# Transformer block with modulated causal linear attention and routed expert feed-forward

A Trainium2 kernel in raw Bass, and a series of changes to it. Each change is traced through the code, then its result is given.

The kernel runs one block on five engine programs that are ordered only by semaphores. Eight groups of four token tiles pass through normalisation, a causal linear attention in 64-token chunks with a running sum in the PSUM bank `ST`, and a routing stage that scatters each token's row into per-expert regions of `sorted_rows`. Then 39 slots of 128 rows are loaded by the sync queue, transposed and multiplied on the tensor engine, passed through GELU on the scalar engine, finished on the vector engine and scattered to the output by the gpsimd queue. Slot rows reuse the attention buffers `v_m[0]` and `q_m[0]` in a ring of six, and `yrow_ready`, `row_in` and `row_out` guard each ring position. The first 17 slots start from tiles known to be full before routing has ended.

## The inputs

The reference program's inputs, by name, type and shape:

~~~text
L0_attn_x: float32 [2, 2048, 128]
L0_attn_w_attn: float32 [128, 384]
L0_attn_w_proj: float32 [128, 128]
L0_ffn_W1: float32 [8, 128, 512]
L0_ffn_W2: float32 [8, 512, 128]
L0_ffn_Wg: float32 [128, 8]
L0_ffn_bg: float32 [8]
L0_c: float32 [2, 128]
L0_wmod: float32 [128, 768]
~~~

## The kernel

This version passes the check below. Parts that the changes do not touch are left out, as marked.

~~~python
from contextlib import ExitStack
import concourse.bass as bass
from concourse import mybir
F32 = mybir.dt.float32
I32 = mybir.dt.int32
ALU = mybir.AluOpType
ACT = mybir.ActivationFunctionType
AX = mybir.AxisListType
B, T, C = 2, 2048, 128
HEADS, HD = 16, 8
E, HID = 8, 512
P = 128
NT = B * T // P
GT = 4
HEAD, TAIL = slice(0, 2 * GT), slice(2 * GT, NT)
FIRST, LAST = (0, 1), (2, 3)
G = NT // GT
L = 64
HC = HID // P
SLOT_TILES = NT + E - 1
EXPERT_TILES = NT + 1
REGION = EXPERT_TILES * P
CHUNKS = GT * P // L
QUADS = 4
ROW = 3 * C + 8
NO_TOKEN = 8192
RING = 6
WBUFS = 3
ROUNDS = -(-SLOT_TILES // RING)
EARLY = GT * (G - 2) - (E - 1)
OPEN = -(-EARLY // RING)
CLOSING = 3
TURN_AT, LOGITS_AT, RANK_AT, SCATTER_AT = 4, 5, 6, 6
EPS = 1e-5
DEN_EPS = 1e-6
MOD_MIN = 0.25
def wait_ge(eng, sem, value):
    if not isinstance(value, int) or value > 0:
        eng.wait_ge(sem, value)
class Count:
    def __init__(self, eng, sem, before=0):
        self.eng, self.sem, self.before, self.n = eng, sem, before, 0
    def link(self, *instructions):
        for ins in instructions:
            if ins is not None:
                self.n += 1
                ins.then_inc(self.sem, 1)
        self.eng.wait_ge(self.sem, self.before + self.n)
def build(nc, x, w_attn, w_proj, w1, w2, wg, bg, c, wmod, out):
    sorted_rows = nc.dram_tensor("sorted_rows", ((E * EXPERT_TILES + 1) * P, ROW), F32, kind="Internal").ap()
    with ExitStack() as ctx:
        def sb(name, shape, dt=F32):
            return ctx.enter_context(nc.sbuf_tensor(name, shape, dt))
        def sem(name):
            return ctx.enter_context(nc.semaphore(name))
# ... lines 56 to 71 left out
        ca1_col = sb("ca1_col", [P, B])
        mod_bc = sb("mod_bc", [P, B, 4, C])
        gate_a = sb("gate_a", [P, B, 2, C])
        gate_s = sb("gate_s", [P, B, 2, C])
        ident = sb("ident", [P, P])
        ones = sb("ones", [P, P])
        zeros = sb("zeros", [P, ROW])
        upper = sb("upper", [P, P])
        block = sb("block", [P, P])
        block_b = sb("block_b", [P, B, P])
        quad_head = sb("quad_head", [P, QUADS])
        causal = sb("causal", [P, QUADS, L])
        iota_tok = sb("iota_tok", [1, E, NT])
        iota_tile = sb("iota_tile", [1, ROUNDS * RING, E])
        prefer = sb("prefer", [P, GT, E])
        stats = sb("stats", [P, NT, 6])
        mean = sb("mean", [P, NT])
        var = sb("var", [P, NT])
        diff = sb("diff", [P, NT])
# ... lines 91 to 105 left out
        q_m = [sb(f"q_m{n}", [P, QUADS, GT * P]) for n in range(2)]
        k_n = [sb(f"k_n{n}", [P, CHUNKS, C]) for n in range(2)]
        v_n = [sb(f"v_n{n}", [P, CHUNKS, L]) for n in range(2)]
        v_m = [sb(f"v_m{n}", [P, CHUNKS, 2, C]) for n in range(2)]
        z_t = [sb(f"z_t{n}", [P, GT * P]) for n in range(2)]
        qz = sb("qz", [P, GT * P])
        den = sb("den", [P, GT * HEADS])
        den_inv = sb("den_inv", [P, GT * HEADS])
        rden = [sb(f"rden{n}", [P, GT * P]) for n in range(2)]
        probs = sb("probs", [P, 2, B, QUADS, QUADS * L])
        state = sb("state", [P, 2, B, C])
        y_n = sb("y_n", [P, 2, B, P])
        h2_t = sb("h2_t", [P, GT * P])
        logit = sb("logit", [P, GT, E])
        best = sb("best", [P, GT])
        onehot = sb("onehot", [P, GT, E])
        counts = sb("counts", [P, E, GT + 1])
        carry = sb("carry", [P, E, GT + 1])
        place = sb("place", [P, E, GT + 1])
        pick_row = sb("pick_row", [P, GT, E])
# ... lines 126 to 145 left out
        done_e = sb("done_e", [1, E + 1])
        done_step = sb("done_step", [1, E])
        done_first = sb("done_first", [1, 1])
        gelu_warm = sb("gelu_warm", [P, 1])
        flat_v = [v_m[n][:].rearrange("p n a c -> p (n a c)") for n in range(2)]
        gelu = [flat_v[1][:, n * HID:(n + 1) * HID].rearrange("p (k c) -> p k c", k=HC) for n in range(2)]
        flat_q = [q_m[n][:].rearrange("p a t -> p (a t)") for n in range(2)]
        y_row = [flat_q[0][:, n * C:(n + 1) * C] for n in range(RING)]
        slot_row = [flat_v[0][:, n * ROW:(n + 1) * ROW] for n in range(RING - 1)] + [flat_q[0][:, RING * C:RING * C + ROW]]
        y_gated, h_col = ([flat_q[1][:, (2 * i + n) * P:(2 * i + n + 1) * P] for n in range(2)]
                          for i in range(2))
        w1_cur = [k_q[0][:, n, :] for n in range(WBUFS)]
        w2_cur = [k_q[1][:, n, :].rearrange("p (k c) -> p k c", k=HC) for n in range(WBUFS)]
        slot_token = [sb(f"slot_token{n}", [P, 1], I32) for n in range(RING)]
        bank = [ctx.enter_context(nc.psum_tensor(f"bank{n}", [P, 512], F32)) for n in range(8)]
        F0, F1, F2, S0, S1, ST, Y0, Y1 = bank
        score_bank, y_bank = [S0, S1], [Y0, Y1]
        turn_bank, up_bank, down_bank = [F1, F2], [S0, S1], [Y0, Y1, ST]
        LOGIT, RANK, TOTAL = (F0[:, i * GT * E:(i + 1) * GT * E] for i in range(3))
        x_in = [sem(f"x_in{g}") for g in range(G)]
# ... lines 166 to 182 left out
        var2_ready, guess2_ready, norm2_ready, centred, plain_ready = (
            sem(n) for n in ("var2_ready", "guess2_ready", "norm2_ready", "centred", "plain_ready"))
        h2_ready, h2t_mm, h2t_ready, logit_mm, onehot_ready, rank_mm, slots_ready = (
            sem(n) for n in ("h2_ready", "h2t_mm", "h2t_ready", "logit_mm", "onehot_ready", "rank_mm",
                             "slots_ready"))
        scattered = [sem(f"scattered{n}") for n in range(2)]
        early_rows, early_codes, rows_ready, codes_ready = (
            sem(n) for n in ("early_rows", "early_codes", "rows_ready", "codes_ready"))
        tails_ready, closed, gate_rows = sem("tails_ready"), sem("closed"), sem("gate_rows")
        row_in = [sem(f"row_in{n}") for n in range(RING)]
        row_mm, col_ready, w1c_ready, w2c_ready, up_mm, gelu_ready, down_mm, gated_ready, yrow_ready = (
            sem(n) for n in ("row_mm", "col_ready", "w1c_ready", "w2c_ready", "up_mm", "gelu_ready", "down_mm",
                             "gated_ready", "yrow_ready"))
        row_out = [sem(f"row_out{n}") for n in range(RING)]
        def close_runs(eng, queue_experts):
            for e in queue_experts:
                row = eng.value_load(tail_i[0:1, e:e + 1], min_val=e * REGION, max_val=e * REGION + NT * P)
                eng.dma_start(sorted_rows[bass.ds(row, P)], zeros[:]).then_inc(closed, 16)
        x_v = x.rearrange("b (g s p) c -> b g p s c", s=2, p=P)
        out_rows = out.rearrange("b t c -> (b t) c")
# ... lines 203 to 205 left out
        def _(sp):
            with nc.allow_non_contiguous_dma(reason="256 values of c, by column"):
                sp.dma_start(c_col[:], c.rearrange("b c -> c b")).then_inc(c_in, 16)
            sp.dma_start(wmod_sb[:], wmod).then_inc(wmod_in, 16)
            for g in range(G):
                for b in range(B):
                    sp.dma_start(x_all[:, GT * g + 2 * b:GT * g + 2 * b + 2, :], x_v[b, g]).then_inc(x_in[g], 16)
            sp.dma_start(w1_all[:], w1.rearrange("e d h -> d e h")).then_inc(w1_in, 16)
            sp.dma_start(w2_all[:], w2.rearrange("e (k p) d -> p e k d", p=P)).then_inc(w2_in, 16)
            def load(n, ring):
                tile = sp.value_load(t_row_i[0:1, n:n + 1] if isinstance(n, int) else t_row_i[0:1, bass.ds(n, 1)],
                                     min_val=0, max_val=E * EXPERT_TILES)
                wait_ge(sp, yrow_ready, n - RING + 1)
                sp.dma_start(slot_row[ring], sorted_v[bass.ds(tile, 1)].rearrange("o p c -> p (o c)")
                             ).then_inc(row_in[ring], 16)
            sp.wait_ge(early_rows, 1)
            sp.wait_ge(y_mm, 1 + 4 * (G - 1))
            sp.wait_ge(score_mm, 16 * (G - 1))
            for half in range(2):
                sp.wait_ge(scattered[half], 16 * (GT * (G // 2 - 1) + half))
            for n in range(EARLY - CLOSING - 2):
                load(n, n % RING)
            sp.wait_ge(tails_ready, 1)
            close_runs(sp, range(E // 2))
            for n in range(EARLY - CLOSING - 2, EARLY - CLOSING):
                load(n, n % RING)
            close_runs(sp, range(E // 2, E))
            for n in range(EARLY - CLOSING, EARLY):
                load(n, n % RING)
            sp.wait_ge(rows_ready, 1)
            sp.wait_ge(closed, 16 * E)
            for half in range(2):
                sp.wait_ge(scattered[half], 16 * (NT // 2 + half))
            for n in range(EARLY, RING * OPEN):
                load(n, n % RING)
            with sp.Fori(OPEN, ROUNDS - 1) as k:
                for ring in range(RING):
                    load(RING * k + ring, ring)
            for n in range(RING * (ROUNDS - 1), SLOT_TILES):
                load(n, n % RING)
            for ring in range(RING):
                sp.wait_ge(row_out[ring], 16 * len(range(ring, SLOT_TILES, RING)))
        @blk.gpsimd
        def _(pool):
            chain = Count(pool, pool_chain)
            chain.link(nc.gpsimd.memset(zeros[:], 0.0))
            pool.dma_start(sorted_v[E * EXPERT_TILES], zeros[:]).then_inc(scattered[1], 16)
            chain.link(nc.gpsimd.memset(ident[:], 0.0))
            nc.gpsimd.affine_select(out=ident[:], in_=ident[:], compare_op=ALU.not_equal, fill=1.0, base=0,
# ... lines 255 to 262 left out
            nc.gpsimd.affine_select(out=bl, in_=bl, compare_op=ALU.is_ge, fill=0.0, base=HD - 1,
                                    pattern=[[HD, HEADS], [0, HD]], channel_multiplier=-1).then_inc(masks, 1)
            chain.link(nc.gpsimd.memset(causal[:], 1.0))
            for half in range(2):
                rows = slice(L * half, L * half + L)
                nc.gpsimd.affine_select(out=causal[rows], in_=causal[rows], compare_op=ALU.is_ge, fill=0.0, base=0,
                                        pattern=[[0, QUADS], [1, L]], channel_multiplier=-1).then_inc(masks, 1)
                pool.wait_ge(masks, 2 + half)
            for n in range(2):
# ... lines 272 to 274 left out
            for n in range(2):
                nc.gpsimd.memset(k_n[n][:], 0.0).then_inc(masks, 1)
            for n in range(2):
                chain.link(nc.gpsimd.memset(row_buf[n][:, :, 3 * C:ROW], 0.0))
# ... lines 279 to 320 left out
            def route_root(r):
                pool.wait_ge(var2_ready, r + 1)
                nc.gpsimd.tensor_tensor(guess2[:], var2[:], minus_half[:], ALU.pow).then_inc(guess2_ready, 1)
# ... lines 324 to 334 left out
            def route_scatter(r, par):
                there = r + 1 if isinstance(r, int) else pool.to_reg(r + 1)
                pool.wait_ge(gate_rows, 2)
                pool.wait_ge(slots_ready, there)
                for t in range(GT):
                    pool.indirect_dma_start(sorted_rows,
                                            bass.IndirectOffsetOnAxis(ap=slot_i[par][:, t:t + 1], axis=0),
                                            row_buf[par][:, t, :], None).then_inc(scattered[par], 16)
            def route(r, par):
                route_root(r)
                route_norm(r, par)
                route_scatter(r, par)
# ... lines 347 to 352 left out
            route_scatter(G - 2, 0)
            def rows_out(n, ring):
                ready = n + 1 if isinstance(n, int) else pool.to_reg(n + 1)
                pool.wait_ge(gate_rows, 2)
                pool.wait_ge(yrow_ready, ready)
                pool.indirect_dma_start(out_rows, bass.IndirectOffsetOnAxis(ap=slot_token[ring][:], axis=0),
                                        y_row[ring], None, bounds_check=B * T - 1, oob_is_err=False
                                        ).then_inc(row_out[ring], 16)
            for n in range(RING * OPEN):
                if n == SCATTER_AT:
# ... lines 363 to 370 left out
        def _(act):
            act.dma_start(wqkv[:], w_attn).then_inc(wqkv_in, 16)
            act.dma_start(wproj[:], w_proj).then_inc(wproj_in, 16)
            act.dma_start(wg_sb[:], wg).then_inc(wgate_in, 16)
            act.dma_start(bg_row[:], bg.rearrange("(o e) -> o e", o=1)).then_inc(wgate_in, 16)
            chain = Count(act, act_chain)
# ... lines 377 to 404 left out
            def masked_q(f, par):
                act.wait_ge(q_ready, f + 1)
                for a in range(QUADS):
                    last = nc.scalar.activation(q_m[par][:, a, :], q_t[par][:], ACT.Copy, scale=quad_head[:, a:a + 1])
                last.then_inc(qm_ready, 1)
# ... lines 410 to 434 left out
            def front_rden(f, par):
                act.wait_ge(inv_mm, f + 1)
                nc.scalar.activation(rden[par][:], F2[:], ACT.Copy).then_inc(rden_ready, 1)
            def route_turned(r):
                act.wait_ge(h2t_mm, r + 1)
                nc.scalar.activation(h2_t[:], F0[:], ACT.Copy).then_inc(h2t_ready, 1)
            def step(g, par, chain, front=True, norm=True, route=True):
                f, fpar = g + 1, 1 - par
                if front:
                    front_ht(f)
                    front_exp(f, chain)
                    front_v(f, fpar)
                    front_kn(f, fpar)
                if norm:
                    front_norm(f + 1)
                if route:
                    route_turned(g - 1)
                if front:
                    masked_q(f, fpar)
                    front_rden(f, fpar)
# ... lines 455 to 458 left out
            front_ht(0)
            act.wait_ge(quad_ready, 1)
            front_exp(0, chain)
            act.wait_ge(masks, 9)
# ... lines 463 to 477 left out
            def pick_w1(n, wbuf, code, j):
                wait_ge(act, up_mm, n - WBUFS + 1)
                nc.scalar.activation(w1_cur[wbuf], w1_all[:, bass.ds((code >> (3 * j)) & (E - 1), 1)].rearrange(
                    "p o h -> p (o h)"), ACT.Copy).then_inc(w1c_ready, 1)
            def column(n, par):
                wait_ge(act, up_mm, n - 1)
                act.wait_ge(row_mm, n + 1)
                nc.scalar.activation(h_col[par], turn_bank[par][:, 0:P], ACT.Copy).then_inc(col_ready, 1)
            def hidden(n, par):
                wait_ge(act, down_mm, n - 1)
                act.wait_ge(up_mm, n + 1)
                nc.scalar.activation(gelu[par], up_bank[par][:].rearrange("p (k c) -> p k c", k=HC),
                                     ACT.Gelu_apprx_tanh).then_inc(gelu_ready, 1)
            def load_code(codes, k):
                return act.value_load(codes[0:1, k:k + 1] if isinstance(k, int) else codes[0:1, bass.ds(k, 1)],
                                      min_val=0, max_val=E ** RING - 1)
# ... lines 494 to 501 left out
            for n in range(RING * OPEN):
# ... lines 503 to 509 left out
                else:
# ... lines 511 to 514 left out
                    pick_w1(ahead, ahead % WBUFS, then, ahead % RING)
            def experts(k, edge):
                code = load_code(t_code, k)
                for j in range(RING):
                    n = RING * k + j
                    if not edge or n < SLOT_TILES:
                        hidden(n, j % 2)
                    if not edge or n + 2 < SLOT_TILES:
                        column(n + 2, j % 2)
                    if j == RING - WBUFS and not edge:
                        code = load_code(t_code, k + 1)
                    if not edge or n + WBUFS < SLOT_TILES:
                        pick_w1(n + WBUFS, j % WBUFS, code, (j + WBUFS) % RING)
# ... lines 528 to 531 left out
        def _(dve):
            V = nc.vector
# ... lines 534 to 542 left out
            def newton(rstd, guess, tmp, var, chain):
                chain.link(V.tensor_tensor(tmp, guess, guess, ALU.mult))
                chain.link(V.tensor_tensor(tmp, tmp, var, ALU.mult))
                chain.link(V.tensor_scalar(tmp, tmp, -0.5, 1.5, ALU.mult, ALU.add))
                return V.tensor_tensor(rstd, guess, tmp, ALU.mult)
            def first_spread(groups, tiles):
                for g in groups:
                    dve.wait_ge(x_in[g], 32)
                    for t in range(GT):
                        last = V.bn_stats(stats[:, GT * g + t, :], x_all[:, GT * g + t, :])
                chain.link(last)
                spread(stats[:, tiles, :], mean[:, tiles], diff[:, tiles], var[:, tiles], chain
                       ).then_inc(var_ready, 1)
            def first_rstd(tiles):
                chain.link(newton(rstd[:, tiles], root[:, tiles], diff[:, tiles], var[:, tiles], chain))
                V.scalar_tensor_tensor(out=shift[:, tiles], in0=mean[:, tiles], scalar=-1.0, in1=rstd[:, tiles],
                                       op0=ALU.mult, op1=ALU.mult).then_inc(norm_ready, 1)
# ... lines 560 to 567 left out
            first_spread(range(2), HEAD)
            dve.wait_ge(cols_mm, 1)
            V.tensor_copy(sa_col[:], F1[:, 0:B])
            V.tensor_scalar(ca1_col[:], F1[:, B:2 * B], 1.0, None, ALU.add)
            V.tensor_copy(bg_bc[:], F2[:, 0:E])
            dve.wait_ge(root_ready, 1)
            chain.link(V.reciprocal(root[:, HEAD], root[:, HEAD]))
            first_rstd(HEAD)
            dve.wait_ge(masks, 1)
            V.tensor_copy(block_b[:], block[:].unsqueeze(1).broadcast_to([P, B, P]))
            V.tensor_reduce(quad_head[:], block[:].rearrange("p (q a j) -> p a q j", q=QUADS, a=QUADS)[:, :, :, 0],
                            AX.X, ALU.add).then_inc(quad_ready, 1)
            V.memset(den[:, 0:1], 0.0).then_inc(y_ready, 2)
            V.memset(den[:, 1:2], 0.0).then_inc(x1_ready, 1)
            first_spread(range(2, G), TAIL)
            dve.wait_ge(mod_mm, 1)
            for b in range(B):
                last = V.tensor_copy(mod_bc[:, b].rearrange("p k c -> p (k c)"), [S0, S1][b][:])
                last.then_inc(probs_ready, 1)
            dve.wait_ge(masks, 3)
            def front_elu_q(f, par):
                dve.wait_ge(eq_ready, f + 1)
                V.scalar_tensor_tensor(out=q_t[par][:], in0=F1[:], scalar=0.0, in1=exp_q[:], op0=ALU.max,
                                       op1=ALU.add).then_inc(q_ready, 1)
            def front_elu_k(f, par):
                dve.wait_ge(ek_ready, f + 1)
                V.scalar_tensor_tensor(out=k_t[par][:], in0=F2[:], scalar=0.0, in1=exp_k[:], op0=ALU.max,
                                       op1=ALU.add).then_inc(k_ready, 1)
            def first_z_and_rden(chain):
# ... lines 597 to 601 left out
                chain.link(last)
                V.tensor_tensor(qz[:], z_t[0][:], q_t[0][:], ALU.mult).then_inc(qz_ready, 1)
                rden_and_slots(0, 0, 0, chain, True, False)
            def core_probs(g, s, b, quads=range(QUADS)):
                wait_ge(dve, y_mm, 4 * g + 2 * s - 1)
                for q in quads:
                    dve.wait_ge(score_mm, 16 * g + 8 * s + 4 * b + q + 1)
                    V.tensor_tensor(probs[:, s, b, q, :], score_bank[q % 2][:, 0:QUADS * L],
                                    causal[:].rearrange("p a t -> p (a t)"), ALU.mult).then_inc(probs_ready, 1)
            def core_state(g, u):
                dve.wait_ge(kv_mm, 4 * g + u + 1)
                V.tensor_tensor(state[:, u % 2].rearrange("p b (q h r) -> p (b q) h r", q=QUADS, h=2),
                                ST[:, 0:B * L].rearrange("p (n r) -> p n r", r=2 * HD).unsqueeze(2).broadcast_to(
                                    [P, B * QUADS, 2, 2 * HD]),
                                block_b[:].rearrange("p b (q h r) -> p (b q) h r", q=QUADS, h=2), ALU.mult
                                ).then_inc(state_ready, 1)
            def core_y(g, par, u):
                s, half = u // 2, u % 2
                if u == 0:
                    dve.wait_ge(rden_ready, g + 1)
                dve.wait_ge(y_mm, 4 * g + u + 2)
                r = rden[par][:].rearrange("p (b s h t) -> p b s h t", b=B, s=2, h=2)[:, :, s, half, :]
                V.tensor_tensor(y_n[:, s, :, L * half:L * half + L],
                                y_bank[half][:, 0:2 * L].rearrange("p (b t) -> p b t", b=B), r,
                                ALU.mult).then_inc(y_ready, 1)
            def core_x1(g, par, turn):
# ... lines 628 to 644 left out
            def route_newton(r, chain):
                dve.wait_ge(guess2_ready, r + 1)
                newton(rstd2[:], guess2[:], newton2[:], var2[:], chain).then_inc(norm2_ready, 1)
            def route_modulate(r, par, chain, norm=False):
                if norm:
                    for t in range(GT):
# ... lines 651 to 660 left out
            def z_and_argmax(f, par, r, chain, front, route):
                def scan(b):
                    return V.tensor_tensor_scan(z_t[par][:, 2 * P * b:2 * P * b + 2 * P],
                                                ones[:, 0:1].broadcast_to([P, 2 * P]),
                                                k_t[par][:, 2 * P * b:2 * P * b + 2 * P],
                                                z_t[1 - par][:, 2 * P * b + 2 * P - 1:2 * P * b + 2 * P],
                                                ALU.mult, ALU.add)
# ... lines 668 to 679 left out
                if front:
                    V.tensor_tensor(qz[:], z_t[par][:], q_t[par][:], ALU.mult).then_inc(qz_ready, 1)
                if route:
                    chain.link(a)
# ... lines 684 to 687 left out
            def rden_and_slots(f, r, par, chain, front, route):
# ... lines 689 to 691 left out
                if route:
                    dve.wait_ge(rank_mm, r + 1)
                    a = V.tensor_copy(counts[:, :, 1:GT + 1], TOTAL.rearrange("p (n e) -> p e n", e=E))
                chain.link(a if route else None, b if front else None)
# ... lines 696 to 707 left out
                if front:
                    V.tensor_copy(qz[:].rearrange("p (n j) -> p n j", j=HD),
                                  den_inv[:].unsqueeze(2).broadcast_to([P, GT * HEADS, HD])).then_inc(inv_ready, 1)
                if route:
                    chain.link(a)
# ... lines 713 to 717 left out
            LINKS = 3 + 3 + 1 + 7 + 7
            def step(g, par, turn, chain, front=True, route=True):
                f, fpar = g + 1, 1 - par
                n = chain.n
                core_probs(g, 0, 1, LAST)
                if route:
                    route_stats(g - 1, 1 - par, chain)
                core_y(g, par, 0)
                if not front:
                    early_full(chain)
                    core_state(g, 2)
                    core_probs(g, 1, 0, FIRST)
                if route:
                    route_newton(g - 1, chain)
                if front:
                    front_elu_q(f, fpar)
                    front_elu_k(f, fpar)
                    core_state(g, 2)
                    core_probs(g, 1, 0, FIRST)
                core_probs(g, 1, 0, LAST)
                core_y(g, par, 1)
                if route:
                    route_modulate(g - 1, 1 - par, chain)
                core_probs(g, 1, 1, FIRST)
                if not front:
                    early_table(chain)
                core_probs(g, 1, 1, LAST)
                core_state(g, 3)
                z_and_argmax(f, fpar, g - 1, chain, front, route)
                core_y(g, par, 2)
                if front:
                    core_state(g, 4)
                    core_probs(f, 0, 0, FIRST)
                rden_and_slots(f, g - 1, 1 - par, chain, front, route)
                if front:
                    core_probs(f, 0, 0, LAST)
                core_y(g, par, 3)
                if front:
                    core_state(f, 1)
                    core_probs(f, 0, 1, FIRST)
                else:
                    first_w2()
                core_x1(g, par, turn)
                if front and route:
                    assert chain.n - n == LINKS, chain.n - n
# ... lines 763 to 788 left out
            def early_table(chain):
# ... lines 790 to 802 left out
                chain.link(V.tensor_reduce(code[:, 0:OPEN], digits[:, 0:n].rearrange("o (k r) -> o k r", r=RING), AX.X,
                                           ALU.add))
                V.tensor_copy(early_code[:], code[:, 0:OPEN]).then_inc(early_codes, 1)
            def early_done(chain):
                chain.link(V.tensor_tensor(done_step[:], full_e[:], full_cum[:], ALU.subtract))
                chain.link(V.tensor_scalar(done_step[:], done_step[:], float(EARLY), 0.0, ALU.add, ALU.max))
                chain.link(V.tensor_tensor(done_e[:, 0:E], done_step[:], full_e[:], ALU.min))
                V.tensor_scalar(done_first[:], done_e[:, 0:1], -float(EARLY), None, ALU.add)
                chain.link(V.tensor_tensor(done_step[:], done_e[:, 1:E + 1], done_e[:, 0:E], ALU.subtract))
# ... lines 812 to 821 left out
            def late_table(chain):
# ... lines 823 to 841 left out
                chain.link(V.tensor_reduce(code[:, k:ROUNDS], digits[:, n].rearrange("o (k r) -> o k r", r=RING), AX.X,
                                           ALU.add))
                V.tensor_copy(t_code[:, k:ROUNDS], code[:, k:ROUNDS]).then_inc(codes_ready, 1)
            def load_code(codes, k):
                return dve.value_load(codes[0:1, k:k + 1] if isinstance(k, int) else codes[0:1, bass.ds(k, 1)],
                                      min_val=0, max_val=E ** RING - 1)
            def pick_w2(n, wbuf, code, j):
                wait_ge(dve, down_mm, n - WBUFS + 1)
                V.tensor_copy(w2_cur[wbuf], w2_all[:, bass.ds((code >> (3 * j)) & (E - 1), 1)].rearrange(
                    "p o k c -> p (o k) c")).then_inc(w2c_ready, 1)
            def finish(n, par, ring, bank, k):
                row = slot_row[ring]
                wait_ge(dve, row_in[ring], 16 * k + 16)
                wait_ge(dve, row_out[ring], 16 * k)
                V.tensor_scalar(slot_token[ring][:], row[:, 3 * C:3 * C + 1], float(NO_TOKEN), None, ALU.add)
                dve.wait_ge(down_mm, n + 1)
                V.tensor_tensor(y_gated[par], down_bank[bank][:, 0:C], row[:, 2 * C:3 * C], ALU.mult
                                ).then_inc(gated_ready, 1)
                dve.wait_ge(gated_ready, n + 1)
                V.tensor_tensor(y_row[ring], y_gated[par], row[:, C:2 * C], ALU.add).then_inc(yrow_ready, 1)
            first = []
            def first_w2():
                dve.wait_ge(w2_in, 16)
                dve.wait_ge(early_codes, 1)
                first.extend(load_code(early_code, k) for k in range(OPEN))
                pick_w2(0, 0, first[0], 0)
            def early_slot(n):
                finish(n, n % 2, n % RING, n % WBUFS, n // RING)
                ahead = n + WBUFS
                if ahead < EARLY:
                    pick_w2(ahead, ahead % WBUFS, first[ahead // RING], ahead % RING)
# ... lines 873 to 895 left out
            for n in range(EARLY - WBUFS, RING * OPEN - WBUFS):
                early_slot(n)
                ahead = n + WBUFS
                pick_w2(ahead, ahead % WBUFS, then, ahead % RING)
            def experts(k, edge):
                code = load_code(t_code, k)
                for j in range(RING):
                    n = RING * k + j
                    if not edge or n < SLOT_TILES:
                        pick_w2(n, j % WBUFS, code, j)
                    finish(n - 3, (j + 1) % 2, (j - 3) % RING, j % WBUFS, k if j >= 3 else k - 1)
            with dve.Fori(OPEN, ROUNDS - 1) as k:
                experts(k, False)
            experts(ROUNDS - 1, True)
        @blk.tensor
        def _(pe):
            mm = nc.tensor.matmul
            pe.wait_ge(c_ready, 1)
            pe.wait_ge(wmod_in, 16)
            pe.wait_ge(wgate_in, 32)
            pe.wait_ge(consts, 2)
            for k in range(2):
                mm(F1[:, B * k:B * k + B], wmod_sb[:, k * C:(k + 1) * C], c_silu[:], start=True, stop=True)
            mm(F2[:, 0:E], ones[0:1, :], bg_row[:], start=True, stop=True).then_inc(cols_mm, 1)
            for b in range(B):
                mm([S0, S1][b][:], c_bc[:, b, :], wmod_sb[:, 2 * C:6 * C], start=True, stop=True)
            pe.wait_ge(pool_chain, 1)
            mm(ST[:, 0:P], zeros[:, 0:P], zeros[:, 0:P], start=True, stop=True).then_inc(kv_mm, 1)
            mm(ST[:, 0:P], zeros[:, 0:P], zeros[:, 0:P], start=False, stop=True,
               skip_group_check=True).then_inc(y_mm, 1)
            mm(ST[:, 0:P], zeros[:, 0:P], zeros[:, 0:P], start=False, stop=True,
               skip_group_check=True).then_inc(mod_mm, 1)
            def front_x(f):
                pe.wait_ge(xhat_ready, f + 1)
# ... lines 930 to 935 left out
            def front_qkv(f):
                pe.wait_ge(ht_ready, f + 1)
                pe.wait_ge(kn_ready, f)
                mm(F1[:], wqkv[:, 0:C], h_t[:], start=True, stop=True).then_inc(q_mm, 1)
                pe.wait_ge(rden_ready, f)
                mm(F2[:], wqkv[:, C:2 * C], h_t[:], start=True, stop=True).then_inc(k_mm, 1)
                wv = wqkv[:, 2 * C:3 * C].rearrange("p (q h r) -> p q h r", q=QUADS, h=2)
                for n in range(CHUNKS):
# ... lines 944 to 947 left out
            def front_kt(f, par):
                pe.wait_ge(k_ready, f + 1)
                eye = ident[:].rearrange("p (q h r) -> p q h r", q=QUADS, h=2)
                for n in range(CHUNKS):
                    for half in range(2):
                        last = mm(F1[L * half:L * half + L, n * L:(n + 1) * L], k_t[par][:, n * L:(n + 1) * L],
                                  eye[:, :, half, :], start=True, stop=True)
                last.then_inc(kt_mm, 1)
            def front_den(f):
                pe.wait_ge(qz_ready, f + 1)
                for t in range(GT):
                    last = mm(F2[:, HEADS * t:HEADS * t + HEADS], qz[:, t * P:(t + 1) * P],
                              block[:].rearrange("p (h j) -> p h j", j=HD)[:, :, 0], start=True, stop=True)
                last.then_inc(den_mm, 1)
            def front_inv(f):
                pe.wait_ge(inv_ready, f + 1)
                for t in range(GT):
                    last = nc.tensor.transpose(F2[:, t * P:(t + 1) * P], qz[:, t * P:(t + 1) * P], ident[:])
                last.then_inc(inv_mm, 1)
            def core_scores(g, par, s, b, quads=range(QUADS)):
                t = 2 * b + s
                if s == 0 and b == 0:
                    pe.wait_ge(qm_ready, g + 1)
                    pe.wait_ge(kq_ready, g + 1)
                for q in quads:
                    pe.wait_ge(probs_ready, 16 * g + 8 * s + 4 * b + q + 1)
                    for n in range(2):
                        tok = t * P + n * L
                        for half in range(2):
                            last = mm(score_bank[q % 2][L * half:L * half + L, 2 * L * n:2 * L * n + 2 * L],
                                      k_q[par][:, q, tok:tok + L], q_m[par][:, 2 * half:2 * half + 2, tok:tok + L],
                                      start=True, stop=True)
                    last.then_inc(score_mm, 1)
            def core_across(g, par, u):
                s, half = u // 2, u % 2
                pe.wait_ge(state_ready, 4 * g + u + 1)
                pe.wait_ge(y_ready, 4 * g + u + 1)
                for b in range(B):
                    tok = (2 * b + s) * P + half * L
                    mm(y_bank[half][:, b * L:b * L + L], state[:, half, b, :], q_t[par][:, tok:tok + L],
                       start=(b == 0), stop=False, skip_group_check=True)
                if u == 0:
                    pe.wait_ge(kn_ready, g + 1)
                    pe.wait_ge(v_ready, g + 1)
                for b in range(B):
                    n = 2 * (2 * b + s) + half
                    last = mm(ST[:, b * L:(b + 1) * L], k_n[par][:, n, :], v_n[par][:, n, :], start=False,
                              stop=True, skip_group_check=True)
                last.then_inc(kv_mm, 1)
            def core_within(g, par, u):
                s, half = u // 2, u % 2
                masked = 2 + 16 * g + 8 * s + 8
                masked = masked if isinstance(masked, int) else pe.to_reg(masked)
                pe.wait_ge(masks, 5)
                pe.wait_ge(probs_ready, masked)
                for b in range(B):
                    for a in range(2):
                        for q in range(QUADS):
                            last = mm(y_bank[half][32 * q:32 * q + 32, b * L:b * L + L],
                                      v_m[par][:, 2 * (2 * b + s) + half, a, 32 * q:32 * q + 32],
                                      probs[:, s, b, q, (2 * half + a) * L:(2 * half + a + 1) * L], start=False,
                                      stop=(a == 1), skip_group_check=True)
                last.then_inc(y_mm, 1)
            def core_proj(g, front, route):
                if route:
# ... lines 1013 to 1019 left out
                last.then_inc(proj_mm, 1)
            def route_turn(r, par, front=False):
                pe.wait_ge(h2_ready, r + 1)
                if front:
                    pe.wait_ge(v_ready, r + 3)
                for t in range(GT):
                    last = nc.tensor.transpose(F0[:, t * P:(t + 1) * P], row_buf[par][:, t, 0:C], ident[:])
                last.then_inc(h2t_mm, 1)
            def route_logits(r):
                pe.wait_ge(h2t_ready, r + 1)
                for t in range(GT):
                    last = mm(LOGIT[:, t * E:(t + 1) * E], h2_t[:, t * P:(t + 1) * P], wg_sb[:],
                              start=True, stop=True)
                last.then_inc(logit_mm, 1)
            def route_rank(r):
                pe.wait_ge(onehot_ready, r + 1)
                hot = onehot[:].rearrange("p n e -> p (n e)")
                mm(RANK, upper[:], hot, start=True, stop=True)
                mm(TOTAL, ones[:], hot, start=True, stop=True).then_inc(rank_mm, 1)
            def step(g, par, front=True, route=True):
                f, fpar = g + 1, 1 - par
                core_scores(g, par, 0, 1, LAST)
                if front:
                    front_x(f)
                core_within(g, par, 0)
                if front:
                    front_qkv(f)
                core_across(g, par, 1)
                core_scores(g, par, 1, 0, FIRST)
                core_scores(g, par, 1, 0, LAST)
                core_within(g, par, 1)
                if front:
                    front_kt(f, fpar)
                core_across(g, par, 2)
                core_scores(g, par, 1, 1, FIRST)
                if route:
                    route_turn(g - 1, 1 - par, front)
                core_scores(g, par, 1, 1, LAST)
                if route:
                    route_logits(g - 1)
                core_within(g, par, 2)
                core_across(g, par, 3)
                if front:
                    core_scores(f, fpar, 0, 0, FIRST)
                    front_den(f)
                if route:
                    route_rank(g - 1)
                core_within(g, par, 3)
                if front:
                    core_scores(f, fpar, 0, 0, LAST)
                    core_across(f, fpar, 0)
                    core_scores(f, fpar, 0, 1, FIRST)
                    front_inv(f)
                core_proj(g, front, route)
# ... lines 1074 to 1080 left out
            core_across(0, 0, 0)
            core_scores(0, 0, 0, 1, FIRST)
            pe.wait_ge(gates_ready, 1)
            step(0, 0, route=False)
            with pe.Fori(0, G // 2 - 1) as k:
                step(2 * k + 1, 1)
                step(2 * k + 2, 0)
            step(G - 1, 1, front=False)
            def expert_turn(n, ring, k):
                pe.wait_ge(row_in[ring], 16 * k + 16)
                wait_ge(pe, col_ready, n - 1)
                nc.tensor.transpose(turn_bank[ring % 2][:, 0:P], slot_row[ring][:, 0:C], ident[:]).then_inc(row_mm, 1)
            def expert_up(n, par, wbuf):
                pe.wait_ge(w1c_ready, n + 1)
                pe.wait_ge(col_ready, n + 1)
                wait_ge(pe, gelu_ready, n - 1)
                for j in range(HC):
                    last = mm(up_bank[par][:, j * P:(j + 1) * P], w1_cur[wbuf][:, j * P:(j + 1) * P], h_col[par],
                              start=True, stop=True)
                last.then_inc(up_mm, 1)
            def expert_down(n, par, wbuf):
# ... lines 1102 to 1112 left out
            for n in range(RING * OPEN):
# ... lines 1114 to 1121 left out
                expert_down(n, n % 2, n % WBUFS)
            def experts(k, edge):
                for j in range(RING):
                    n = RING * k + j
                    if not edge or n + 2 < SLOT_TILES:
                        expert_turn(n + 2, (j + 2) % RING, k + (j + 2) // RING)
                    if not edge or n + 1 < SLOT_TILES:
                        expert_up(n + 1, (j + 1) % 2, (j + 1) % WBUFS)
                    if not edge or n < SLOT_TILES:
                        expert_down(n, j % 2, j % WBUFS)
# ... lines 1132 to 1134 left out
_INS = ['L0_attn_x', 'L0_attn_w_attn', 'L0_attn_w_proj', 'L0_ffn_W1', 'L0_ffn_W2', 'L0_ffn_Wg', 'L0_ffn_bg', 'L0_c',
        'L0_wmod']
_OUTS = [((2, 2048, 128), 'float32')]
def kernel(**inputs):
# ... lines 1139 to 1144 left out
    for name in _INS:
        a = _np.ascontiguousarray(inputs[name])
        arrays[f"in_{name}_dram"] = a
        args.append(nc.dram_tensor(f"in_{name}_dram", a.shape, _mybir.dt.from_np(a.dtype), kind="ExternalInput").ap())
    for i, (shape, dtype) in enumerate(_OUTS):
        dt = _mybir.dt.from_np(_np.dtype(dtype))
        args.append(nc.dram_tensor(f"out_{i}_dram", shape, dt, kind="ExternalOutput").ap())
# ... lines 1152 to 1156 left out
~~~

## The check

Each version is built for the chip and then run in the instruction-level simulator with its race detector on. The run must end, and the outputs must be finite and agree with the reference within bounds. A version can fail by a data race (a PSUM bank conflict among them), a semaphore race, a deadlock, NaN or inf, wrong values, a read of memory that it has not written, or a refusal by the build. The simulator fills memory that was never written with NaN and refuses most reads of bytes that still belong to an earlier tile.

## Change 1, to the kernel above

~~~diff
--- before.py
+++ after.py
@@ -152,6 +152,9 @@
         flat_q = [q_m[n][:].rearrange("p a t -> p (a t)") for n in range(2)]
         y_row = [flat_q[0][:, n * C:(n + 1) * C] for n in range(RING)]
         slot_row = [flat_v[0][:, n * ROW:(n + 1) * ROW] for n in range(RING - 1)] + [flat_q[0][:, RING * C:RING * C + ROW]]
+        flat_probs = probs[:].rearrange("p s b q t -> p (s b q t)")
+        own_row = [flat_probs[:, n * ROW:(n + 1) * ROW] for n in range(10)] + [
+            flat_q[1][:, 4 * P + n * ROW:4 * P + (n + 1) * ROW] for n in range(2)]
         y_gated, h_col = ([flat_q[1][:, (2 * i + n) * P:(2 * i + n + 1) * P] for n in range(2)]
                           for i in range(2))
         w1_cur = [k_q[0][:, n, :] for n in range(WBUFS)]
@@ -190,6 +193,7 @@
             sem(n) for n in ("early_rows", "early_codes", "rows_ready", "codes_ready"))
         tails_ready, closed, gate_rows = sem("tails_ready"), sem("closed"), sem("gate_rows")
         row_in = [sem(f"row_in{n}") for n in range(RING)]
+        own_in = [sem(f"own_in{n}") for n in range(RING * (OPEN - 1))]
         row_mm, col_ready, w1c_ready, w2c_ready, up_mm, gelu_ready, down_mm, gated_ready, yrow_ready = (
             sem(n) for n in ("row_mm", "col_ready", "w1c_ready", "w2c_ready", "up_mm", "gelu_ready", "down_mm",
                              "gated_ready", "yrow_ready"))
@@ -212,12 +216,16 @@
                     sp.dma_start(x_all[:, GT * g + 2 * b:GT * g + 2 * b + 2, :], x_v[b, g]).then_inc(x_in[g], 16)
             sp.dma_start(w1_all[:], w1.rearrange("e d h -> d e h")).then_inc(w1_in, 16)
             sp.dma_start(w2_all[:], w2.rearrange("e (k p) d -> p e k d", p=P)).then_inc(w2_in, 16)
+            def tile_of(n):
+                return sp.value_load(t_row_i[0:1, n:n + 1] if isinstance(n, int) else t_row_i[0:1, bass.ds(n, 1)],
+                                     min_val=0, max_val=E * EXPERT_TILES)
+            def fetch(tile, row, there):
+                sp.dma_start(row, sorted_v[bass.ds(tile, 1)].rearrange("o p c -> p (o c)")).then_inc(there, 16)
             def load(n, ring):
-                tile = sp.value_load(t_row_i[0:1, n:n + 1] if isinstance(n, int) else t_row_i[0:1, bass.ds(n, 1)],
-                                     min_val=0, max_val=E * EXPERT_TILES)
-                wait_ge(sp, yrow_ready, n - RING + 1)
-                sp.dma_start(slot_row[ring], sorted_v[bass.ds(tile, 1)].rearrange("o p c -> p (o c)")
-                             ).then_inc(row_in[ring], 16)
+                tile = tile_of(n)
+                if not isinstance(n, int) or n >= RING * OPEN:
+                    sp.wait_ge(yrow_ready, n - RING + 1)
+                fetch(tile, slot_row[ring], row_in[ring])
             sp.wait_ge(early_rows, 1)
             sp.wait_ge(y_mm, 1 + 4 * (G - 1))
             sp.wait_ge(score_mm, 16 * (G - 1))
~~~

The change defines `own_row` views and `own_in` semaphores, splits `load` into `tile_of` and `fetch`, and applies the `yrow_ready` wait only to register-valued `n` or `n >= RING * OPEN`. Two things are to be checked: whether the twelve added `own_in` semaphores fit the core's supply, and whether every `slot_row[ring]` refill below `RING * OPEN` comes after the last read of that ring's previous row.

The printed declarations make 50 semaphores, and the printed code names 45 more. `RING * (OPEN - 1)` adds 12, which gives 107 in the printed lines against the 256 per core stated in the Trainium skill, "Trainium Kernel Development and Optimization". No added line waits on `own_in`, so the first place holds.

`for n in range(EARLY - CLOSING - 2):` issues loads 0 to 11 on SP. `RING * OPEN` is 18, so `if not isinstance(n, int) or n >= RING * OPEN:` leaves all of them without a wait. Load 6 writes `slot_row[0]`, columns 0 to 391 of `v_m[0]`, where load 0 put its row. The turn of slot 0 waits for `row_in[0]` at 16 and transposes `slot_row[ring][:, 0:C]`.

SP's waits ahead of load 6, among them `y_mm` at 29 and `score_mm` at 112 for groups 0 to 6, all stand before load 0, while that turn waits for load 0. Nothing orders load 6 behind that transpose, so this is a data race, and slot 0 can receive slot 6's rows. The token copy in `finish` is equally exposed, as are the product and sum, which stand behind `down_mm`; the transpose alone is enough for the failure.

Verdict: it fails with a data race.

Result: the version failed with a data race.

~~~text
RaceCondition: Single-core race (core 0)
WRITE(v_m0) without proper synchronization with prior op READ(v_m0) which is PE instruction #1631, but this WRITE is only synchronized with PE instructions through #1572. The current op is SDMA packets on HWDGE queue of SP (qSPDynamicHW) engines 0,1,2,3,4,5,6,7,8,9,10,11,12,13,14,15 (#26 on engine 0).
Prior Instruction I-4579 :  PE Matmult wait:S[row_in0]>=16 out=[dt.float32@bank1_set:[[512, 128], [1, 128]]] in=[dt.float32@ident_set:[[128, 128], [1, 128]], dt.float32@v_m0_set:[[2048, 128], [1, 128]]] start_tensor_calc=True stop_tensor_calc=True is_transpose=True tile_size=(128, 128) tile_position=(0, 0)  update:S[row_mm]++1
[cut]
~~~

## Change 2, to the kernel above

~~~diff
--- before.py
+++ after.py
@@ -29,7 +29,6 @@
 ROUNDS = -(-SLOT_TILES // RING)
 EARLY = GT * (G - 2) - (E - 1)
 OPEN = -(-EARLY // RING)
-CLOSING = 3
 TURN_AT, LOGITS_AT, RANK_AT, SCATTER_AT = 4, 5, 6, 6
 EPS = 1e-5
 DEN_EPS = 1e-6
@@ -152,6 +151,9 @@
         flat_q = [q_m[n][:].rearrange("p a t -> p (a t)") for n in range(2)]
         y_row = [flat_q[0][:, n * C:(n + 1) * C] for n in range(RING)]
         slot_row = [flat_v[0][:, n * ROW:(n + 1) * ROW] for n in range(RING - 1)] + [flat_q[0][:, RING * C:RING * C + ROW]]
+        flat_probs = probs[:].rearrange("p s b q t -> p (s b q t)")
+        own_row = [flat_probs[:, n * ROW:(n + 1) * ROW] for n in range(10)] + [
+            flat_q[1][:, 4 * P + n * ROW:4 * P + (n + 1) * ROW] for n in range(2)]
         y_gated, h_col = ([flat_q[1][:, (2 * i + n) * P:(2 * i + n + 1) * P] for n in range(2)]
                           for i in range(2))
         w1_cur = [k_q[0][:, n, :] for n in range(WBUFS)]
@@ -190,6 +192,7 @@
             sem(n) for n in ("early_rows", "early_codes", "rows_ready", "codes_ready"))
         tails_ready, closed, gate_rows = sem("tails_ready"), sem("closed"), sem("gate_rows")
         row_in = [sem(f"row_in{n}") for n in range(RING)]
+        own_in = [sem(f"own_in{n}") for n in range(RING * (OPEN - 1))]
         row_mm, col_ready, w1c_ready, w2c_ready, up_mm, gelu_ready, down_mm, gated_ready, yrow_ready = (
             sem(n) for n in ("row_mm", "col_ready", "w1c_ready", "w2c_ready", "up_mm", "gelu_ready", "down_mm",
                              "gated_ready", "yrow_ready"))
@@ -212,32 +215,34 @@
                     sp.dma_start(x_all[:, GT * g + 2 * b:GT * g + 2 * b + 2, :], x_v[b, g]).then_inc(x_in[g], 16)
             sp.dma_start(w1_all[:], w1.rearrange("e d h -> d e h")).then_inc(w1_in, 16)
             sp.dma_start(w2_all[:], w2.rearrange("e (k p) d -> p e k d", p=P)).then_inc(w2_in, 16)
+            def tile_of(n):
+                return sp.value_load(t_row_i[0:1, n:n + 1] if isinstance(n, int) else t_row_i[0:1, bass.ds(n, 1)],
+                                     min_val=0, max_val=E * EXPERT_TILES)
+            def fetch(tile, row, there):
+                sp.dma_start(row, sorted_v[bass.ds(tile, 1)].rearrange("o p c -> p (o c)")).then_inc(there, 16)
             def load(n, ring):
-                tile = sp.value_load(t_row_i[0:1, n:n + 1] if isinstance(n, int) else t_row_i[0:1, bass.ds(n, 1)],
-                                     min_val=0, max_val=E * EXPERT_TILES)
-                wait_ge(sp, yrow_ready, n - RING + 1)
-                sp.dma_start(slot_row[ring], sorted_v[bass.ds(tile, 1)].rearrange("o p c -> p (o c)")
-                             ).then_inc(row_in[ring], 16)
+                tile = tile_of(n)
+                if not isinstance(n, int) or n >= RING * OPEN:
+                    sp.wait_ge(yrow_ready, n - RING + 1)
+                fetch(tile, slot_row[ring], row_in[ring])
             sp.wait_ge(early_rows, 1)
             sp.wait_ge(y_mm, 1 + 4 * (G - 1))
             sp.wait_ge(score_mm, 16 * (G - 1))
             for half in range(2):
                 sp.wait_ge(scattered[half], 16 * (GT * (G // 2 - 1) + half))
-            for n in range(EARLY - CLOSING - 2):
-                load(n, n % RING)
+            for n in range(RING):
+                load(n, n)
+            sp.wait_ge(y_mm, 1 + 4 * G)
+            for n in range(RING, EARLY):
+                fetch(tile_of(n), own_row[n - RING], own_in[n - RING])
             sp.wait_ge(tails_ready, 1)
-            close_runs(sp, range(E // 2))
-            for n in range(EARLY - CLOSING - 2, EARLY - CLOSING):
-                load(n, n % RING)
-            close_runs(sp, range(E // 2, E))
-            for n in range(EARLY - CLOSING, EARLY):
-                load(n, n % RING)
+            close_runs(sp, range(E))
             sp.wait_ge(rows_ready, 1)
             sp.wait_ge(closed, 16 * E)
             for half in range(2):
                 sp.wait_ge(scattered[half], 16 * (NT // 2 + half))
             for n in range(EARLY, RING * OPEN):
-                load(n, n % RING)
+                fetch(tile_of(n), own_row[n - RING], own_in[n - RING])
             with sp.Fori(OPEN, ROUNDS - 1) as k:
                 for ring in range(RING):
                     load(RING * k + ring, ring)
@@ -850,8 +855,12 @@
                 V.tensor_copy(w2_cur[wbuf], w2_all[:, bass.ds((code >> (3 * j)) & (E - 1), 1)].rearrange(
                     "p o k c -> p (o k) c")).then_inc(w2c_ready, 1)
             def finish(n, par, ring, bank, k):
-                row = slot_row[ring]
-                wait_ge(dve, row_in[ring], 16 * k + 16)
+                if isinstance(n, int) and RING <= n < RING * OPEN:
+                    row = own_row[n - RING]
+                    dve.wait_ge(own_in[n - RING], 16)
+                else:
+                    row = slot_row[ring]
+                    dve.wait_ge(row_in[ring], 16 if isinstance(n, int) and n < RING else 16 * k + 16 - 16 * (OPEN - 1))
                 wait_ge(dve, row_out[ring], 16 * k)
                 V.tensor_scalar(slot_token[ring][:], row[:, 3 * C:3 * C + 1], float(NO_TOKEN), None, ALU.add)
                 dve.wait_ge(down_mm, n + 1)
@@ -904,7 +913,8 @@
                     if not edge or n < SLOT_TILES:
                         pick_w2(n, j % WBUFS, code, j)
                     finish(n - 3, (j + 1) % 2, (j - 3) % RING, j % WBUFS, k if j >= 3 else k - 1)
-            with dve.Fori(OPEN, ROUNDS - 1) as k:
+            experts(OPEN, False)
+            with dve.Fori(OPEN + 1, ROUNDS - 1) as k:
                 experts(k, False)
             experts(ROUNDS - 1, True)
         @blk.tensor
@@ -1087,9 +1097,14 @@
                 step(2 * k + 2, 0)
             step(G - 1, 1, front=False)
             def expert_turn(n, ring, k):
-                pe.wait_ge(row_in[ring], 16 * k + 16)
+                if isinstance(n, int) and RING <= n < RING * OPEN:
+                    row = own_row[n - RING]
+                    pe.wait_ge(own_in[n - RING], 16)
+                else:
+                    row = slot_row[ring]
+                    pe.wait_ge(row_in[ring], 16 if isinstance(n, int) and n < RING else 16 * k + 16 - 16 * (OPEN - 1))
                 wait_ge(pe, col_ready, n - 1)
-                nc.tensor.transpose(turn_bank[ring % 2][:, 0:P], slot_row[ring][:, 0:C], ident[:]).then_inc(row_mm, 1)
+                nc.tensor.transpose(turn_bank[ring % 2][:, 0:P], row[:, 0:C], ident[:]).then_inc(row_mm, 1)
             def expert_up(n, par, wbuf):
                 pe.wait_ge(w1c_ready, n + 1)
                 pe.wait_ge(col_ready, n + 1)
~~~

The change loads slots `RING` to `RING * OPEN - 1` into `own_row` buffers with `own_in` semaphores, issues `close_runs` once, and peels one DVE round. Two things are to be checked: whether `probs` and `q_m[1]` have had their last reads when `y_mm` reaches `1 + 4 * G`, and whether the rebased `row_in` thresholds in `finish` and `expert_turn` match the loads issued per ring.

`y_mm` gets 1 from the warm-up product and 1 from each `core_within`, four per group, so 33 is reached by unit 3 of group 7. `core_within` is the printed reader of `probs`. It waits there for `probs_ready` at 130, which is 2 plus 16 for each of 8 groups, so every write is in. `core_scores` reads `q_m[1]`, and its last call for group 7 precedes that unit. The Trainium skill, "PSUM — Partial Sum Buffer", has MATMULs complete in program order, so both buffers are free at 33. `own_row` takes 3920 of 4096 `probs` columns and columns 512 to 1295 of `q_m[1]`, clear of `y_gated` and `h_col` below 512.

Loads 0 to 5 raise each `row_in` to 16; loads 6 to 17 raise the twelve `own_in` once each. Slot 6k + ring with k ≥ 3 is its ring's load number k - 1, and `16 * k + 16 - 16 * (OPEN - 1)` equals 16(k - 1). Ring 0 gets loads 0, 18, 24, 30 and 36, the 80 that k = 6 asks. `experts(OPEN, False)` hands `finish` the integers 15 to 17, which select `own_row`; the loop then starts at slot 21.

Verdict: it passes the check.

Result: the version passed the check.

## Change 3, on top of change 2

~~~diff
--- before.py
+++ after.py
@@ -77,7 +77,7 @@
         zeros = sb("zeros", [P, ROW])
         upper = sb("upper", [P, P])
         block = sb("block", [P, P])
-        block_b = sb("block_b", [P, B, P])
+        block_b = sb("block_b", [P, B, 4 * HD])
         quad_head = sb("quad_head", [P, QUADS])
         causal = sb("causal", [P, QUADS, L])
         iota_tok = sb("iota_tok", [1, E, NT])
@@ -112,7 +112,7 @@
         den_inv = sb("den_inv", [P, GT * HEADS])
         rden = [sb(f"rden{n}", [P, GT * P]) for n in range(2)]
         probs = sb("probs", [P, 2, B, QUADS, QUADS * L])
-        state = sb("state", [P, 2, B, C])
+        state = sb("state", [P, 2, B, 4 * HD])
         y_n = sb("y_n", [P, 2, B, P])
         h2_t = sb("h2_t", [P, GT * P])
         logit = sb("logit", [P, GT, E])
@@ -579,9 +579,12 @@
             chain.link(V.reciprocal(root[:, HEAD], root[:, HEAD]))
             first_rstd(HEAD)
             dve.wait_ge(masks, 1)
-            V.tensor_copy(block_b[:], block[:].unsqueeze(1).broadcast_to([P, B, P]))
-            V.tensor_reduce(quad_head[:], block[:].rearrange("p (q a j) -> p a q j", q=QUADS, a=QUADS)[:, :, :, 0],
-                            AX.X, ALU.add).then_inc(quad_ready, 1)
+            chain.link(V.tensor_reduce(quad_head[:], block[:].rearrange("p (q a j) -> p a q j", q=QUADS, a=QUADS
+                                                                       )[:, :, :, 0], AX.X, ALU.add))
+            for b in range(B):
+                last = V.tensor_copy(block_b[:, b].rearrange("p (a j) -> p a j", j=HD),
+                                     quad_head[:].unsqueeze(2).broadcast_to([P, QUADS, HD]))
+            last.then_inc(quad_ready, 1)
             V.memset(den[:, 0:1], 0.0).then_inc(y_ready, 2)
             V.memset(den[:, 1:2], 0.0).then_inc(x1_ready, 1)
             first_spread(range(2, G), TAIL)
@@ -615,10 +618,10 @@
                                     causal[:].rearrange("p a t -> p (a t)"), ALU.mult).then_inc(probs_ready, 1)
             def core_state(g, u):
                 dve.wait_ge(kv_mm, 4 * g + u + 1)
-                V.tensor_tensor(state[:, u % 2].rearrange("p b (q h r) -> p (b q) h r", q=QUADS, h=2),
-                                ST[:, 0:B * L].rearrange("p (n r) -> p n r", r=2 * HD).unsqueeze(2).broadcast_to(
-                                    [P, B * QUADS, 2, 2 * HD]),
-                                block_b[:].rearrange("p b (q h r) -> p (b q) h r", q=QUADS, h=2), ALU.mult
+                V.tensor_tensor(state[:, u % 2].rearrange("p b (h r) -> p b h r", h=2),
+                                ST[:, 0:B * 2 * HD].rearrange("p (b r) -> p b r", r=2 * HD).unsqueeze(2).broadcast_to(
+                                    [P, B, 2, 2 * HD]),
+                                block_b[:].rearrange("p b (h r) -> p b h r", h=2), ALU.mult
                                 ).then_inc(state_ready, 1)
             def core_y(g, par, u):
                 s, half = u // 2, u % 2
@@ -966,8 +969,10 @@
             def front_den(f):
                 pe.wait_ge(qz_ready, f + 1)
                 for t in range(GT):
-                    last = mm(F2[:, HEADS * t:HEADS * t + HEADS], qz[:, t * P:(t + 1) * P],
-                              block[:].rearrange("p (h j) -> p h j", j=HD)[:, :, 0], start=True, stop=True)
+                    for j in range(4):
+                        rows = slice(32 * j, 32 * j + 32)
+                        last = mm(F2[rows, HEADS * t:HEADS * t + HEADS], qz[:, t * P + 32 * j:t * P + 32 * j + 32],
+                                  block[:].rearrange("p (h j) -> p h j", j=HD)[:, :, 0], start=True, stop=True)
                 last.then_inc(den_mm, 1)
             def front_inv(f):
                 pe.wait_ge(inv_ready, f + 1)
@@ -990,20 +995,24 @@
                     last.then_inc(score_mm, 1)
             def core_across(g, par, u):
                 s, half = u // 2, u % 2
-                pe.wait_ge(state_ready, 4 * g + u + 1)
                 pe.wait_ge(y_ready, 4 * g + u + 1)
-                for b in range(B):
-                    tok = (2 * b + s) * P + half * L
-                    mm(y_bank[half][:, b * L:b * L + L], state[:, half, b, :], q_t[par][:, tok:tok + L],
-                       start=(b == 0), stop=False, skip_group_check=True)
                 if u == 0:
                     pe.wait_ge(kn_ready, g + 1)
                     pe.wait_ge(v_ready, g + 1)
+                pe.wait_ge(state_ready, 4 * g + u + 1)
                 for b in range(B):
                     n = 2 * (2 * b + s) + half
-                    last = mm(ST[:, b * L:(b + 1) * L], k_n[par][:, n, :], v_n[par][:, n, :], start=False,
-                              stop=True, skip_group_check=True)
+                    for q in range(QUADS):
+                        last = mm(ST[32 * q:32 * q + 32, 2 * HD * b:2 * HD * (b + 1)],
+                                  k_n[par][:, n, 32 * q:32 * q + 32], v_n[par][:, n, 2 * HD * q:2 * HD * (q + 1)],
+                                  start=False, stop=True, skip_group_check=True)
                 last.then_inc(kv_mm, 1)
+                for b in range(B):
+                    tok = (2 * b + s) * P + half * L
+                    for q in range(QUADS):
+                        rows = slice(32 * q, 32 * q + 32)
+                        mm(y_bank[half][rows, b * L:b * L + L], state[rows, half, b, :], q_t[par][rows, tok:tok + L],
+                           start=(b == 0), stop=False, skip_group_check=True)
             def core_within(g, par, u):
                 s, half = u // 2, u % 2
                 masked = 2 + 16 * g + 8 * s + 8
@@ -1038,14 +1047,19 @@
             def route_logits(r):
                 pe.wait_ge(h2t_ready, r + 1)
                 for t in range(GT):
-                    last = mm(LOGIT[:, t * E:(t + 1) * E], h2_t[:, t * P:(t + 1) * P], wg_sb[:],
-                              start=True, stop=True)
+                    for j in range(4):
+                        rows = slice(32 * j, 32 * j + 32)
+                        last = mm(LOGIT[rows, t * E:(t + 1) * E], h2_t[:, t * P + 32 * j:t * P + 32 * j + 32], wg_sb[:],
+                                  start=True, stop=True)
                 last.then_inc(logit_mm, 1)
             def route_rank(r):
                 pe.wait_ge(onehot_ready, r + 1)
                 hot = onehot[:].rearrange("p n e -> p (n e)")
-                mm(RANK, upper[:], hot, start=True, stop=True)
-                mm(TOTAL, ones[:], hot, start=True, stop=True).then_inc(rank_mm, 1)
+                for out_of, table in ((RANK, upper), (TOTAL, ones)):
+                    for j in range(4):
+                        rows = slice(32 * j, 32 * j + 32)
+                        last = mm(out_of[rows], table[:, rows], hot, start=True, stop=True)
+                last.then_inc(rank_mm, 1)
             def step(g, par, front=True, route=True):
                 f, fpar = g + 1, 1 - par
                 core_scores(g, par, 0, 1, LAST)
~~~

The change shrinks `state` and `block_b` to 32 columns per batch, splits several matmuls by 32-partition quadrant, and issues the `ST` update before the `y_bank` products in `core_across`. Two things are to be checked: whether `core_state` still overwrites `state` only after its `y_bank` readers finish, given the earlier `kv_mm`, and whether the compact `ST`, `block_b` and `state` columns keep each head's values aligned.

Number the calls i = 4g + u. `core_across` i issues its `ST` products, whose last raises `kv_mm` to i + 2, then the `y_bank` products that read half i % 2 of `state`. `core_state` i waits for `kv_mm` at i + 1, raised by the `ST` products of call i - 1. Its half was last read by the `y_bank` products of call i - 2, issued before those. The Trainium skill, "PSUM — Partial Sum Buffer", has MATMULs complete in program order, so those reads are over. The `ST` update waits for `state_ready` at i + 1, after `core_state` i has read `ST`.

For rows of quadrant q, column 16b + r of `ST` now sums the product that stood at column 64b + 16q + r. `block` is one where row and column share a head, so only columns 32q to 32q + 31 survived the mask. `quad_head[p, a]` is one where row p's head modulo 4 is a; repeated over 8 columns it is that 32-column mask. The `ST` products therefore drop only values that the mask zeroed, and the `y_bank` products drop only zeros; the splits in `front_den`, `route_logits` and `route_rank` divide the output rows and drop nothing. With `start=(b == 0)` each quadrant clears its own bits, and b = 1 overwrites other columns.

Verdict: it passes the check.

Result: the version passed the check.
